# A change to a kernel

A Trainium2 kernel in Tile. Each change is traced through the code before it is run; then its result is given, and at the end why.

## The inputs

From the reference program:

~~~python
kernel_name = 'mk_sandwich_d1_jaxref_r4_da72ca'
_drawn_inputs = setup_inputs
def setup_inputs(seed: int=0):
    np.random.seed(seed)
    _w = jnp.asarray
    def _L0_attn_setup():
        import jax, jax.numpy as jnp
        import numpy as np
        DIM = 256
        DIM_HEAD = 64
        HEADS = DIM // DIM_HEAD
        B, N = (2, 512)
        LN_EPS = 1e-05
        RMS_EPS = 1e-08
        def _rmsnorm(x, gamma):
            d = x.shape[-1]
            norm = jnp.linalg.norm(x, axis=-1, keepdims=True) * d ** (-0.5)
            return x / jnp.maximum(norm, RMS_EPS) * gamma
        def _layernorm(x, gamma, beta):
            mu = jnp.mean(x, axis=-1, keepdims=True)
            var = jnp.var(x, axis=-1, keepdims=True)
            return (x - mu) * jax.lax.rsqrt(var + LN_EPS) * gamma + beta
        key = jax.random.key(seed)
        ks = jax.random.split(key, 8)
        s = DIM ** (-0.5)
        return {'x': jax.random.normal(ks[0], (B, N, DIM), dtype=jnp.float32), 'ln_gamma': jnp.ones((DIM,), jnp.float32), 'ln_beta': jnp.zeros((DIM,), jnp.float32), 'q_gamma': jnp.ones((DIM_HEAD,), jnp.float32), 'k_gamma': jnp.ones((DIM_HEAD,), jnp.float32), 'w_q': jax.random.normal(ks[1], (DIM, DIM), jnp.float32) * s, 'w_k': jax.random.normal(ks[2], (DIM, DIM), jnp.float32) * s, 'w_v': jax.random.normal(ks[3], (DIM, DIM), jnp.float32) * s, 'w_o': jax.random.normal(ks[4], (DIM, DIM), jnp.float32) * s, 'b_o': jnp.zeros((DIM,), jnp.float32)}
    _L0_attn_in = _L0_attn_setup()
    def _L0_ffn_setup():
        import jax, jax.numpy as jnp
        import numpy as np
        B, S, H, E = (2, 2048, 256, 8)
        SCALE = 0.5
        key = jax.random.key(seed)
        k1, k2 = jax.random.split(key)
        x = jax.random.normal(k1, (B, S, H), dtype=jnp.float32)
        gate_w = jax.random.normal(k2, (E, H), dtype=jnp.float32) * 0.02
        coeff = SCALE * (1.0 + 0.05 * jnp.arange(E, dtype=jnp.float32))
        expert_w = coeff[:, None, None] * jnp.eye(H, dtype=jnp.float32)
        return {'x': x, 'gate_w': gate_w, 'expert_w': expert_w}
    _L0_ffn_in = _L0_ffn_setup()
    _d = {'L0_attn_x': _L0_attn_in['x'], 'L0_attn_ln_gamma': _L0_attn_in['ln_gamma'], 'L0_attn_ln_beta': _L0_attn_in['ln_beta'], 'L0_attn_q_gamma': _L0_attn_in['q_gamma'], 'L0_attn_k_gamma': _L0_attn_in['k_gamma'], 'L0_attn_w_q': _L0_attn_in['w_q'], 'L0_attn_w_k': _L0_attn_in['w_k'], 'L0_attn_w_v': _L0_attn_in['w_v'], 'L0_attn_w_o': _L0_attn_in['w_o'], 'L0_attn_b_o': _L0_attn_in['b_o'], 'L0_ffn_gate_w': _L0_ffn_in['gate_w'], 'L0_ffn_expert_w': _L0_ffn_in['expert_w']}
    _x0 = _d['L0_attn_x']
    _d['L0_attn_x'] = jax.random.normal(jax.random.fold_in(jax.random.key(seed), 1), (2, 2048, 256), dtype=_x0.dtype)
    del _x0
    return _d
def setup_inputs(seed=0):
    import zlib
    import numpy as np
    out = dict(_drawn_inputs(seed))
    spreads = {'L0_attn_ln_gamma': (1.0, 0.2),
     'L0_attn_ln_beta': (0.0, 0.1),
     'L0_attn_q_gamma': (1.0, 0.2),
     'L0_attn_k_gamma': (1.0, 0.2),
     'L0_attn_b_o': (0.0, 0.1)}
    factors = {}
    for name, (base, spread) in spreads.items():
        noise = np.random.default_rng([zlib.crc32(name.encode()), seed]).standard_normal(out[name].shape)
        drawn = base * np.exp(spread * noise) if base else spread * noise
        out[name] = jnp.asarray(drawn.astype(out[name].dtype))
    for name, factor in factors.items():
        out[name] = (out[name] * factor).astype(out[name].dtype)
    return out
~~~

## The kernel

This version passes the check below. Parts that the changes do not touch are left out, as marked.

~~~python
from contextlib import ExitStack
import concourse.bass as bass
import concourse.tile as tile
from concourse import mybir
from concourse.masks import make_identity, make_upper_triangular
from concourse._compat import with_exitstack
F32 = mybir.dt.float32
I32 = mybir.dt.int32
U32 = mybir.dt.uint32
AF = mybir.ActivationFunctionType
ALU = mybir.AluOpType
AX = mybir.AxisListType
LN_EPS = 1e-5
RMS_EPS = 1e-8
GAMMA_MAX = 5.0
@with_exitstack
def kernel_body(
    ctx: ExitStack,
    tc: tile.TileContext,
    x: bass.AP,
    ln_gamma: bass.AP,
    ln_beta: bass.AP,
# ... lines 23 to 32 left out
):
    nc = tc.nc
    P = 128
    B, N, D = x.shape
    E = gate_w.shape[0]
    DH = q_gamma.shape[0]
    H = D // DH
    NCH = D // P
    NT = N // P
    NTT = B * NT
    KB = 512
    NKB = N // KB
    QT4 = KB // P
    XG = 4
    HP = P // DH
    const = ctx.enter_context(tc.tile_pool(name="const", bufs=1))
    store = ctx.enter_context(tc.tile_pool(name="store", bufs=1))
    x_f = x.rearrange("b n d -> (b n) d")
    out_f = out.rearrange("b n d -> (b n) d")
    xs = {}
    def load_x(g, pool, tag="xg", bufs=2):
        if pool:
            xs[g] = pool.tile([P, XG, D], F32, tag=tag, name=f"x{g}", bufs=bufs)
        else:
            xs[g] = xs[g - 2]
        nc.sync.dma_start(
            out=xs[g],
            in_=x_f[g * XG * P : (g + 1) * XG * P, :].rearrange("(c p) d -> p c d", p=P),
        )
    def x_tile(t):
        return xs[t // XG][:, t % XG, :]
    gq_all = const.tile([P, DH], F32, tag="gq_all", name="gq_all")
    gk_all = const.tile([P, DH], F32, tag="gk_all", name="gk_all")
# ... lines 66 to 68 left out
    def load_raw(raw, src, name, eng=nc.scalar):
        w = raw.tile([P, NCH, D], F32, tag="wraw", name=name)
        eng.dma_start(out=w, in_=src.rearrange("(c p) i -> p c i", p=P))
        return w
    g_ln = const.tile([P, NCH], F32, tag="g_ln", name="g_ln")
    b_ln = const.tile([P, NCH], F32, tag="b_ln", name="b_ln")
# ... lines 75 to 78 left out
    raw = early.enter_context(tc.tile_pool(name="raw_w", bufs=2))
    wq_raw = load_raw(raw, w_q, "wq_raw")
    wk_raw = load_raw(raw, w_k, "wk_raw")
    ident = const.tile([P, P], F32, tag="ident", name="ident")
    make_identity(nc, ident)
    eps = const.tile([P, 1], F32, tag="eps", name="eps")
    nc.gpsimd.memset(eps, LN_EPS)
    mhalf = const.tile([P, 2 * H], F32, tag="mhalf", name="mhalf")
    nc.gpsimd.memset(mhalf, -0.5)
    ones = const.tile([P, 1], F32, tag="ones", name="ones")
    nc.gpsimd.memset(ones, 1.0)
    eidx = const.tile([P, E], F32, tag="eidx", name="eidx")
    for e in range(E):
        nc.gpsimd.memset(eidx[:, e : e + 1], float(e - E))
    g_q = const.tile([P, 1], F32, tag="g_q", name="g_q")
    g_k = const.tile([P, 1], F32, tag="g_k", name="g_k")
# ... lines 95 to 97 left out
    bo = const.tile([P, D], F32, tag="bo", name="bo")
    nc.gpsimd.dma_start(out=bo, in_=b_o.partition_broadcast(P))
    gate_raw = const.tile([E, D], F32, tag="gate_raw", name="gate_raw")
    nc.gpsimd.dma_start(out=gate_raw, in_=gate_w)
    gqk = const.tile([P, DH], F32, tag="gqk", name="gqk")
    nc.vector.tensor_tensor(gqk, gq_all, gk_all, ALU.mult)
    gqk2 = const.tile([P, DH], F32, tag="gqk2", name="gqk2")
    nc.vector.tensor_tensor(gqk2, gqk, gqk, ALU.mult)
    gmx2 = const.tile([P, 1], F32, tag="gmx2", name="gmx2")
    nc.vector.tensor_reduce(gmx2, gqk2, AX.X, ALU.max)
    bounded = const.tile([P, 1], I32, tag="bounded", name="bounded")
    nc.vector.tensor_scalar(bounded, gmx2, GAMMA_MAX**2, None, ALU.is_le)
    bound = const.tile([P, 1], F32, tag="bound", name="bound")
    nc.scalar.activation(bound, gmx2, AF.Sqrt, scale=float(DH))
    nbound = const.tile([P, 1], F32, tag="nbound", name="nbound")
    nc.vector.tensor_scalar(nbound, bound, -1.0, None, ALU.mult)
    wqkT = const.tile([P, NCH, 2, D], F32, tag="wqkT", name="wqkT")
    wvT = const.tile([P, NCH, D], F32, tag="wvT", name="wvT")
    woT = const.tile([P, NCH, D], F32, tag="woT", name="woT")
    gateT = const.tile([P, NCH, E], F32, tag="gateT", name="gateT")
    def turn_weight(w, pt, dst):
        for ic in range(NCH):
            for oc in range(NCH):
                nc.tensor.transpose(
                    pt[:, ic * NCH + oc, :], w[:, oc, ic * P : (ic + 1) * P], ident
                )
        nc.vector.tensor_copy(dst, pt.rearrange("p (i o) c -> p i (o c)", i=NCH))
    psum_w = early.enter_context(
        tc.tile_pool(name="psum_w", bufs=2, space=bass.MemoryType.PSUM)
    )
    for i, (w, name) in enumerate(((wq_raw, "pt_wq"), (wk_raw, "pt_wk"))):
        pt = psum_w.tile([P, KB // P, P], F32, tag="ps_w", name=name)
        turn_weight(w, pt, wqkT[:, :, i, :])
    early.close()
    def turn_gate(pt):
        for ic in range(NCH):
            nc.tensor.transpose(
                pt[:, ic, :E], gate_raw[:, ic * P : (ic + 1) * P], ident[:E, :E]
            )
        nc.vector.tensor_copy(gateT, pt[:, :NCH, :E])
    def choose(small, pg, t, pick=None):
        top = small.tile([P, 1], F32, tag="top", name=f"top{t}")
        nc.vector.tensor_reduce(top, pg, AX.X, ALU.max)
        tied = small.tile([P, E], F32, tag="tied", name=f"tied{t}")
        nc.vector.scalar_tensor_tensor(tied, pg, top, eidx, ALU.is_equal, ALU.mult)
        first = small.tile([P, 1], F32, tag="first", name=f"first{t}")
        nc.vector.tensor_reduce(first, tied, AX.X, ALU.min)
        if pick is None:
            pick = small.tile([P, E], F32, tag="pick", name=f"pick{t}")
        nc.vector.tensor_scalar(pick, eidx, first, None, ALU.is_equal)
        return pick
    def bounded_path():
        psum = path.enter_context(
            tc.tile_pool(name="psum_b", bufs=1, space=bass.MemoryType.PSUM)
        )
        raw = path.enter_context(tc.tile_pool(name="raw_b", bufs=2))
        wv_raw = load_raw(raw, w_v, "wv_raw", nc.sync)
        wo_raw = load_raw(raw, w_o, "wo_raw", nc.sync)
        small = path.enter_context(tc.tile_pool(name="small_b", bufs=8))
        kv = path.enter_context(tc.tile_pool(name="kv", bufs=2))
# ... lines 158 to 167 left out
        wk = path.enter_context(tc.tile_pool(name="wk", bufs=2))
        route = path.enter_context(tc.tile_pool(name="route", bufs=1))
        dram = path.enter_context(
            tc.tile_pool(name="dram", bufs=1, space=bass.MemoryType.DRAM)
        )
        weTd = dram.tile([E, P, NCH, D], F32, tag="weTd", name="weTd")
        g_q8 = route.tile([P, 1], F32, tag="g_q8", name="g_q8")
        before = route.tile([P, P], F32, tag="before", name="before")
        allones = route.tile([P, P], F32, tag="allones", name="allones")
        col = route.tile([P, P], F32, tag="col", name="col")
        col128 = route.tile([P, NT + E], F32, tag="col128", name="col128")
        token = route.tile([P, NT], F32, tag="token", name="token")
        def four(ps):
            return ps.rearrange("p (a c) -> p a c", c=P)
        def turn_values():
            turn_weight(wv_raw, four(ps_m("pt_wv")), wvT)
            yield
        def turn_rest():
            nc.gpsimd.tensor_scalar(g_q8, g_q, DH**-0.5, None, ALU.mult)
            yield
            turn_weight(wo_raw, four(ps_m("pt_wo")), woT)
            turn_gate(four(ps_m("pt_gate")))
            yield
        def tables():
            make_upper_triangular(nc, before, 1.0, diag=False)
            nc.gpsimd.memset(allones, 1.0)
            for r, step, per_partition in ((col, 1, 0), (col128, P, 0), (token, P, 1)):
                nc.gpsimd.iota(
                    r,
                    [[step, r.shape[-1]]],
                    base=0,
                    channel_multiplier=per_partition,
                    allow_small_or_imprecise_dtypes=True,
                )
            yield
        def ps_m(name):
            return psum.tile([P, KB], F32, tag="ps_m", name=name, bufs=3)
        def ps_s(name):
            return psum.tile([P, HP, KB], F32, tag="ps_s", name=name, bufs=2)
        def rsqrt(dst, src, scale, shift, op):
            n = src.shape[-1]
            t = small.tile([P, 2 * H], F32, tag="rs_t", name="rs_t")
            nc.vector.tensor_scalar(t[:, :n], src, scale, shift, ALU.mult, op)
            nc.gpsimd.tensor_tensor(dst, t[:, :n], mhalf[:, :n], ALU.pow)
        def moments(src, name):
            st = small.tile([P, nc.vector.BN_STATS_DIM], F32, tag="st", name=f"st_{name}")
            nc.vector.bn_stats(st, src)
            mv = small.tile([P, nc.vector.BN_AGGR_DIM], F32, tag="mv", name=f"mv_{name}")
            nc.vector.bn_aggr(mv, st)
            rs = small.tile([P, 1], F32, tag="rs", name=f"rs_{name}")
            return mv, rs
        def norm(src, name, shift=None):
            mv, rs = moments(src, name)
            if shift is None:
                shift = small.tile([P, 1], F32, tag="shift", name=f"shift_{name}")
            if attending:
                rsqrt(rs, mv[:, 1:2], 1.0, LN_EPS, ALU.add)
                nc.gpsimd.tensor_scalar(shift, mv[:, 0:1], rs, -1.0, ALU.mult, ALU.mult)
            else:
                sd = small.tile([P, 1], F32, tag="sd", name=f"sd_{name}")
                nc.scalar.activation(sd, mv[:, 1:2], AF.Sqrt, bias=eps)
                nc.vector.reciprocal(rs, sd)
                nc.vector.tensor_scalar(shift, mv[:, 0:1], rs, -1.0, ALU.mult, ALU.mult)
            return rs, shift
        class Batch:
            def __init__(self, b):
                self.b = b
                self.QT = [None] * NKB
                self.done = set()
                self.KT = kv.tile([P, NCH, N], F32, tag="KT", name=f"KT{b}")
                self.V = kv.tile([P, NT, D], F32, tag="V", name=f"V{b}")
        def project(bt, t):
# ... lines 240 to 244 left out
            xn = wk.tile([P, D], F32, tag="xn", name=f"xn_{n}")
# ... lines 246 to 252 left out
            xnT = wk.tile([P, NCH, P], F32, tag="xnT", name=f"xnT_{n}")
# ... lines 254 to 272 left out
            for c in range(NCH):
                nc.tensor.matmul(
                    pv[:, :D],
                    xnT[:, c, :],
# ... lines 277 to 280 left out
            qk = wk.tile([P, 2 * D], F32, tag="qk", name=f"qk_{n}", bufs=4)
            nc.scalar.copy(qk, pqk)
            nc.scalar.copy(bt.V[:, t, :], pv[:, :D])
            sq = wk.tile([P, 2 * D], F32, tag="sq", name=f"sq_{n}", bufs=1)
            nc.scalar.activation(sq, qk, AF.Square)
            yield
            ss = small.tile([P, 2 * H], F32, tag="ss", name=f"ss_{n}")
# ... lines 288 to 290 left out
            rn = small.tile([P, 2 * H], F32, tag="rn", name=f"rn_{n}")
# ... lines 292 to 294 left out
            nc.vector.tensor_tensor(
                qk3, qk3, rn.unsqueeze(2).to_broadcast([P, 2 * H, DH]), ALU.mult
            )
            yield
            pt = ps_m(f"pt_qk{n}")
            for c in range(2 * NCH):
                nc.tensor.transpose(
                    pt[:, c * P : (c + 1) * P], qk[:, c * P : (c + 1) * P], ident
                )
            cols = bass.ts(t, P)
            qb, j = divmod(t, QT4)
            if bt.QT[qb] is None:
                bt.QT[qb] = kv.tile([P, NCH, KB], F32, tag="QT", name=f"QT{n}", bufs=NKB + 1)
            pt3 = pt.rearrange("p (c n) -> p c n", n=P)
            qt = bt.QT[qb][:, :, bass.ts(j, P)]
            nc.scalar.activation(
                bt.KT[:, :, cols], pt3[:, NCH : 2 * NCH, :], AF.Copy, scale=g_k
            )
            if bt.b == 0:
                nc.vector.tensor_scalar(qt, pt3[:, :NCH, :], g_q8, None, ALU.mult)
            else:
                nc.scalar.activation(qt, pt3[:, :NCH, :], AF.Copy, scale=g_q8)
            bt.done.add(t)
            yield
        def expert_weights(e):
            w = load_raw(raw, expert_w[e], f"we_raw{e}")
            yield
            yield
            wt = raw.tile([P, NCH, D], F32, tag="wraw", name=f"weT{e}")
            turn_weight(w, four(ps_m(f"pt_we{e}")), wt)
            nc.sync.dma_start(out=weTd[e], in_=wt)
            yield
        weD = None
        ring = None
        ring_free = [True] * (NT // NCH)
        def load_experts():
            nonlocal weD, ring
            ring = kv.tile([P, NT, D], F32, tag="V", name="ring")
            weD = kv.tile([P, NCH, E, D], F32, tag="KT", name="weD")
            for e in range(E):
                nc.sync.dma_start(out=weD[:, :, e, :], in_=weTd[e])
            yield
        class Group:
            def __init__(self, name, n):
                self.name, self.T, self.S, self.met = name, n, n + E - 1, 0
                self.picks = route.tile([P, n, E], F32, tag=f"picks{name}", name=f"picks{name}")
                self.pos = route.tile([P, n], U32, tag=f"pos{name}", name=f"pos{name}")
                self.src = route.tile([P, self.S], U32, tag=f"src{name}", name=f"src{name}")
                self.exp = route.tile([P, self.S], I32, tag=f"exp{name}", name=f"exp{name}")
                self.away = route.tile([P, n], F32, tag=f"away{name}", name=f"away{name}")
                rows = dict(x2=n * P, x2n=n * P, fn=self.S * P)
                for k, v in rows.items():
                    setattr(self, k, dram.tile([v, D], F32, tag=k + name, name=k + name))
        def order(gr):
            T, S, n = gr.T, gr.S, gr.name
            ps = ps_m(f"rank{n}")
            picks = gr.picks.rearrange("p t e -> p (t e)")
            nc.tensor.matmul(ps[:, : T * E], before, picks, start=True, stop=True)
            nc.tensor.matmul(ps[:, P : P + T * E], allones, picks, start=True, stop=True)
            rank = ps[:, : T * E].rearrange("p (t e) -> p t e", e=E)
            count = ps[:, P : P + T * E].rearrange("p (t e) -> p t e", e=E)
            def te(name):
                return wk.tile([P, NT, E], F32, tag="te", name=f"{name}{n}", bufs=3)[:, :T, :]
            upto = te("count")
            nc.vector.tensor_copy(upto, count)
            k = 1
            while k < T:
                more = te(f"upto{k}_")
                nc.vector.tensor_copy(more[:, :k, :], upto[:, :k, :])
# ... lines 364 to 368 left out
            over = wk.tile([P, E, NT], F32, tag="over", name=f"over{n}", bufs=1)[:, :, :T]
# ... lines 370 to 375 left out
            tiles = small.tile([P, E], F32, tag="tiles", name=f"tiles{n}")
# ... lines 377 to 379 left out
            while k < E:
                more = small.tile([P, E], F32, tag="tiles", name=f"end{k}_{n}")
# ... lines 382 to 385 left out
            start = small.tile([P, E], F32, tag="start", name=f"start{n}")
# ... lines 387 to 390 left out
            nc.vector.scalar_tensor_tensor(
                w, start.unsqueeze(1).to_broadcast([P, T, E]), float(P), w, ALU.mult, ALU.add
            )
            nc.vector.tensor_tensor(w, w, gr.picks, ALU.mult)
            pos = small.tile([P, NT], F32, tag="pos", name=f"posf{n}", bufs=1)[:, :T]
            nc.vector.tensor_reduce(pos, w, AX.X, ALU.add)
            nc.vector.tensor_copy(gr.pos, pos)
            yield
            sl = wk.tile([P, NT + E, E - 1], F32, tag="over", name=f"sl{n}", bufs=1)[:, :S, :]
# ... lines 400 to 405 left out
            exp = small.tile([P, NT + E], F32, tag="exp", name=f"expf{n}", bufs=1)[:, :S]
            nc.vector.tensor_reduce(exp, sl, AX.X, ALU.add)
            nc.vector.tensor_copy(gr.exp, exp)
            ge = wk.tile([P, NT, NT + E], F32, tag="ge", name=f"ge{n}", bufs=1)[:, :T, : S + 1]
            nc.vector.tensor_tensor(
                ge,
                pos.unsqueeze(2).to_broadcast([P, T, S + 1]),
                col128[:, : S + 1].unsqueeze(1).to_broadcast([P, T, S + 1]),
                ALU.is_ge,
            )
            tile_1 = small.tile([P, NT], F32, tag="t1", name=f"t1{n}", bufs=1)[:, :T]
            nc.vector.tensor_reduce(tile_1, ge, AX.X, ALU.add)
            row = small.tile([P, NT], F32, tag="row", name=f"row{n}", bufs=1)[:, :T]
            nc.vector.tensor_scalar(row, tile_1, -float(P), float(P), ALU.mult, ALU.add)
            nc.vector.tensor_tensor(row, row, pos, ALU.add)
            ids = wk.tile([P, NT, NT + E], F32, tag="ids", name=f"ids{n}", bufs=1)[:, :T, :S]
            nc.vector.tensor_tensor(ids, ge[:, :, :S], ge[:, :, 1:], ALU.subtract)
            nc.vector.tensor_tensor(
                ids, ids, token[:, :T].unsqueeze(2).to_broadcast([P, T, S]), ALU.mult
            )
            inrow = []
            for t in range(0, T, QT4):
                eq = wk.tile([P, 2 * D], F32, tag="qk", name=f"inrow{n}_{t}", bufs=4)
# ... lines 429 to 436 left out
            yield
            ps = ps_m(f"src{n}")
            for t in range(T):
                nc.tensor.matmul(
                    ps[:, :S],
                    inrow[t // QT4][:, t % QT4, :],
# ... lines 443 to 446 left out
            nc.vector.tensor_copy(gr.src, ps[:, :S])
            at = now + 1
            for j in range(S):
                at += 0.5 if at >= len(steps) // PAIR + lead else 1
                queue.append((at, early(places(gr, j))))
            for t in range(T):
                at += 0.5 if at >= len(steps) // PAIR + lead else 1
                queue.append((at + 4, early(collect(gr, t))))
            queue.sort(key=lambda q: q[0])
            yield
        def places(gr, j):
            n = f"{gr.name}{j}"
            xg = wk.tile([P, D], F32, tag="xgath", name=f"xg{n}", bufs=7)
            nc.gpsimd.indirect_dma_start(
                out=xg,
                out_offset=None,
                in_=gr.x2n[:, :],
                in_offset=bass.IndirectOffsetOnAxis(ap=gr.src[:, j : j + 1], axis=0),
                bounds_check=gr.T * P - 1,
                oob_is_err=False,
            )
            e = nc.values_load(
                gr.exp[0:1, j : j + 1],
                engines=[mybir.EngineType.SP],
                min_val=0,
                max_val=E - 1,
            )
            slot = j % (NT // NCH)
            assert ring_free[slot], "a tile of places that still needs its weights"
            ring_free[slot] = False
            w = ring[:, slot * NCH : (slot + 1) * NCH, :]
            nc.sync.dma_start(
                out=w, in_=weTd[bass.ds(e, 1)].rearrange("e p c d -> p (e c) d")
            )
            yield
            if attending:
                yield
            pt = ps_m(f"pt_g{n}")
            for c in range(NCH):
                nc.tensor.transpose(
                    pt[:, c * P : (c + 1) * P], xg[:, c * P : (c + 1) * P], ident
                )
            xT = wk.tile([P, NCH, P], F32, tag="xT", name=f"xT{n}", bufs=5)
            nc.scalar.copy(xT, pt[:, :D].rearrange("p (c n) -> p c n", n=P))
            yield
            pe = ps_m(f"pe{n}")
            for c in range(NCH):
                nc.tensor.matmul(
                    pe[:, :D], xT[:, c, :], w[:, c, :], start=(c == 0), stop=(c == NCH - 1)
                )
            ring_free[slot] = True
            f = wk.tile([P, D], F32, tag="fl", name=f"f{n}", bufs=5)
            nc.vector.tensor_tensor(f, pe[:, :D], xg, ALU.add)
            scale, shift = norm(f, f"f{n}")
            yield
            fn = wk.tile([P, D], F32, tag="fn", name=f"fn{n}")
            nc.scalar.activation(fn, f, AF.Identity, bias=shift, scale=scale)
            nc.sync.dma_start(out=gr.fn[j * P : (j + 1) * P, :], in_=fn)
            yield
        def collect(gr, t):
            n = f"{gr.name}{t}"
            rows = slice(t * P, (t + 1) * P)
            fn = wk.tile([P, D], F32, tag="fg", name=f"fg{n}")
            nc.gpsimd.indirect_dma_start(
                out=fn,
                out_offset=None,
                in_=gr.fn[:, :],
                in_offset=bass.IndirectOffsetOnAxis(ap=gr.pos[:, t : t + 1], axis=0),
                bounds_check=gr.S * P - 1,
                oob_is_err=False,
            )
            x2 = wk.tile([P, D], F32, tag="xr", name=f"x2g{n}")
            nc.sync.dma_start(out=x2, in_=gr.x2[rows, :])
            yield
            yield
            o = wk.tile([P, D], F32, tag="o", name=f"og{n}")
            nc.vector.scalar_tensor_tensor(
                o, x2, gr.away[:, t : t + 1], fn, ALU.add, ALU.add
            )
            tt = gr.first + t
            nc.sync.dma_start(out=out_f[tt * P : (tt + 1) * P, :], in_=o)
            yield
        def tokens(bt, qb, j, oTs, rts, gr):
            tt = bt.b * NT + qb * QT4 + j
            pys = ps_s(f"py{tt}")
            for c in range(NCH):
                for r in range(HP):
                    rows = slice(r * DH, (r + 1) * DH)
                    nc.tensor.matmul(
                        pys[:, r, c * D : (c + 1) * D],
                        oTs[c][rows, bass.ts(j, P)],
                        woT[rows, c, :],
                        start=True,
                        stop=True,
                    )
            y = bo
            for c in range(NCH):
                for r in range(HP):
                    z = wk.tile([P, D], F32, tag="y", name=f"y{tt}_{c}_{r}", bufs=3)
                    nc.vector.scalar_tensor_tensor(
# ... lines 547 to 549 left out
                        y,
                        ALU.mult,
                        ALU.add,
                    )
                    y = z
            xr = wk.tile([P, D], F32, tag="xr", name=f"xr{tt}")
            nc.sync.dma_start(out=xr, in_=x_f[tt * P : (tt + 1) * P, :])
            if gr:
                away = gr.away[:, tt - gr.first : tt - gr.first + 1]
            else:
                away = small.tile([P, 1], F32, tag="away", name=f"away{tt}")
            scale, _ = norm(y, f"z{tt}", away)
            yield
            x2 = wk.tile([P, D], F32, tag="x2", name=f"x2_{tt}", bufs=4)
            nc.vector.scalar_tensor_tensor(x2, y, scale, xr, ALU.mult, ALU.add)
            scale, shift = norm(x2, f"y{tt}")
            yield
            x2n = wk.tile([P, D], F32, tag="x2n", name=f"x2n{tt}", bufs=3)
            nc.scalar.activation(x2n, x2, AF.Identity, bias=shift, scale=scale)
            if gr:
                rows = slice((tt - gr.first) * P, (tt - gr.first + 1) * P)
                nc.sync.dma_start(out=gr.x2[rows, :], in_=x2)
                nc.sync.dma_start(out=gr.x2n[rows, :], in_=x2n)
            yield
            pt = ps_m(f"pt_f{tt}")
            for c in range(NCH):
                nc.tensor.transpose(
                    pt[:, c * P : (c + 1) * P], x2n[:, c * P : (c + 1) * P], ident
                )
            xT = wk.tile([P, NCH, P], F32, tag="xT", name=f"xT{tt}", bufs=5)
            nc.scalar.copy(xT, pt[:, :D].rearrange("p (c n) -> p c n", n=P))
            yield
            pg = ps_m(f"pg{tt}")
            for c in range(NCH):
                nc.tensor.matmul(
                    pg[:, :E],
                    xT[:, c, :],
                    gateT[:, c, :],
                    start=(c == 0),
                    stop=(c == NCH - 1),
                )
            pick = choose(small, pg[:, :E], tt, gr and gr.picks[:, tt - gr.first, :])
            yield
            if gr:
# ... lines 594 to 598 left out
            f = x2n
            EB = KB // D
            for g in range(E // EB):
                pe = ps_m(f"pe{tt}_{g}")
                for c in range(NCH):
                    nc.tensor.matmul(
                        pe,
                        xT[:, c, :],
                        weD[:, c, g * EB : (g + 1) * EB, :].rearrange("p e d -> p (e d)"),
                        start=(c == 0),
                        stop=(c == NCH - 1),
                    )
                for i in range(EB):
                    e = g * EB + i
                    tag = ("f", 2) if e < E - 1 else ("fl", 5)
                    z = wk.tile([P, D], F32, tag=tag[0], name=f"f{tt}_{e}", bufs=tag[1])
                    nc.vector.scalar_tensor_tensor(
                        z,
                        pe[:, i * D : (i + 1) * D],
                        pick[:, e : e + 1],
                        f,
                        ALU.mult,
                        ALU.add,
                    )
                    f = z
            scale, shift = norm(f, f"f{tt}")
            both = small.tile([P, 1], F32, tag="both", name=f"both{tt}")
            nc.gpsimd.tensor_tensor(both, shift, away, ALU.add)
            yield
            o = wk.tile([P, D], F32, tag="o", name=f"o{tt}")
            nc.vector.scalar_tensor_tensor(o, f, scale, x2, ALU.mult, ALU.add)
            nc.vector.tensor_scalar(o, o, both, None, ALU.add)
            nc.sync.dma_start(out=out_f[tt * P : (tt + 1) * P, :], in_=o)
            yield
        queue, running = [], []
        def early(g):
            firsts.add(g)
            return g
        firsts, begun = set(), {}
        def between(now):
            new = []
            while queue and queue[0][0] <= now:
                new.append(queue.pop(0)[1])
                if new[-1] in firsts:
                    next(new[-1])
            old = running[:]
            running.extend(new)
            due = old + [g for g in new if g not in firsts]
            begun.update((g, now) for g in new)
            if now < NT + 4:
# ... lines 649 to 653 left out
        for t in range(NT):
            queue.append((t, project(batches[0], t)))
        steps = [
            (b, qb, c, kc)
            for b in range(B)
            for qb in range(NKB)
            for c in range(NCH)
            for kc in range(NT)
        ]
        groups = []
        for name, first, n in (("A", 0, NT), ("B", NT, NT - QT4)):
            groups.append(Group(name, n))
            groups[-1].first = first
        queue.append((NT + NT * NKB + 4, load_experts()))
        queue.append((2, turn_values()))
        queue.append((3, turn_rest()))
        queue.append((NT + 4, tables()))
        PAIR = 2
        def fetch(g):
            load_x(g, None)
            yield
        def projected(t):
            return NT + 4 + 3 * t
        for t in range(NT):
            queue.append((projected(t), project(batches[1], t)))
        for g in range(2, NTT // XG):
            last = (g - 1) * XG - 1
            queue.append((last + 1 if last < NT else projected(last - NT) + 1, fetch(g)))
        for e in range(E):
            queue.append((NT + 2 * e, expert_weights(e)))
        queue.sort(key=lambda q: q[0])
        def ready(i):
            b, qb, c, kc = steps[i]
            return batches[b].done.issuperset({kc, *range(qb * QT4, (qb + 1) * QT4)})
        def scores(i):
            b, qb, c, kc = steps[i]
            bt = batches[b]
            s = ps_s(f"s{i}")
            for r in range(HP):
                rows = slice(r * DH, (r + 1) * DH)
                nc.tensor.matmul(
                    s[:, r, :],
                    bt.KT[rows, c, bass.ts(kc, P)],
                    bt.QT[qb][rows, c, :],
                    start=True,
                    stop=True,
                )
            p = wk.tile([P, HP, KB], F32, tag="p", name=f"p{i}", bufs=5)
            nc.scalar.activation(p, s, AF.Exp, bias=nbound)
            return p
        def block_sums(i, acc, rt):
            sm = ps_m(f"sm{i}")
            for r in range(HP):
                for j in range(QT4):
# ... lines 708 to 713 left out
                    )
            nc.vector.reciprocal(rt, sm[:, : HP * QT4])
            yield
        def add(i, p):
            nonlocal acc, first
            kc = steps[i][3]
            if kc == 0:
                first = p
            elif kc == 1:
                acc = wk.tile([P, HP, KB], F32, tag="acc", name=f"acc{i}", bufs=2)
                nc.vector.tensor_tensor(acc, first, p, ALU.add)
            else:
                nc.vector.tensor_tensor(acc, acc, p, ALU.add)
        def weigh(i, p):
            nonlocal po
            b, qb, c, kc = steps[i]
            if kc == 0:
                po = psum.tile([P, KB], F32, tag="ps_o", name=f"po{i}", bufs=1)
            for r in range(HP):
                h = c * HP + r
                nc.tensor.matmul(
                    po[r * DH : (r + 1) * DH, :],
                    batches[b].V[:, kc, h * DH : (h + 1) * DH],
# ... lines 737 to 739 left out
                )
        po = acc = first = None
        oTs, rts = [], []
        attending = True
        now = lead = 0
        while not all(ready(i) for i in range(PAIR)):
            between(now)
            now += 1
        held = [scores(i) for i in range(PAIR)]
        for g in range(len(steps) // PAIR):
            mine = range(g * PAIR, (g + 1) * PAIR)
            then = [i + PAIR for i in mine if i + PAIR < len(steps)]
            while not all(ready(i) for i in then):
                between(now)
                now += 1
            lead = now - g
            ahead = [scores(i) for i in then]
            for i, p in zip(mine, held):
                add(i, p)
# ... lines 759 to 762 left out
            held = ahead
            b, qb, c, kc = steps[mine[-1]]
            if kc == NT - 1:
                oT = wk.tile([P, KB], F32, tag="oT", name=f"oT{g}", bufs=4)
                nc.scalar.copy(oT, po)
                rt = small.tile([P, HP * QT4], F32, tag="rt", name=f"rt{g}")
# ... lines 769 to 771 left out
                if c == NCH - 1:
                    tt = b * NT + qb * QT4
                    gr = next((g for g in groups if g.first <= tt < g.first + g.T), None)
                    last = gr and tt + QT4 == gr.first + gr.T
                    gap = 2 if last else 4 if then else 1
                    for j in range(QT4):
                        queue.append(
                            (now + 1 + gap * j, tokens(batches[b], qb, j, oTs, rts, gr))
                        )
                    oTs, rts = [], []
                queue.sort(key=lambda q: q[0])
        attending = False
        while queue or running:
            between(now)
            now += 1
    def general_path():
        psum = path.enter_context(
            tc.tile_pool(name="psum_g", bufs=1, space=bass.MemoryType.PSUM)
        )
        raw = path.enter_context(tc.tile_pool(name="raw_g", bufs=2))
        small = path.enter_context(tc.tile_pool(name="small_g", bufs=4))
        gst = path.enter_context(tc.tile_pool(name="gst", bufs=1))
        weT = gst.tile([P, NCH, E, D], F32, tag="weT", name="weT")
# ... lines 795 to 797 left out
        def ps_s(name):
            return psum.tile([P, KB], F32, tag="ps_s", name=name, bufs=5)
        def ps_t(name):
            return psum.tile([P, KB // P, P], F32, tag="ps_t", name=name, bufs=2)
        def ps_o(name):
            return psum.tile([P, DH], F32, tag="ps_o", name=name, bufs=1)
# ... lines 804 to 806 left out
        def norm_scalars(src, name):
            st = small.tile([P, nc.vector.BN_STATS_DIM], F32, tag="st", name=f"st_{name}")
            nc.vector.bn_stats(st, src)
            mv = small.tile([P, nc.vector.BN_AGGR_DIM], F32, tag="mv", name=f"mv_{name}")
            nc.vector.bn_aggr(mv, st)
            sd = small.tile([P, 1], F32, tag="sd", name=f"sd_{name}")
            nc.scalar.activation(sd, mv[:, 1:2], AF.Sqrt, bias=eps)
            rs = small.tile([P, 1], F32, tag="rsd", name=f"rsd_{name}")
            nc.vector.reciprocal(rs, sd)
            return mv[:, 0:1], rs
        def layernorm(dst, src, name):
            mean, rs = norm_scalars(src, name)
            nc.vector.tensor_scalar(dst, src, mean, rs, ALU.subtract, ALU.mult)
        ys = [gst.tile([P, D], F32, tag=f"y{t}", name=f"y{t}") for t in range(NTT)]
        with ExitStack() as attn_ctx:
            kv = attn_ctx.enter_context(tc.tile_pool(name="kv", bufs=1))
            wk = attn_ctx.enter_context(tc.tile_pool(name="wk", bufs=2))
            def project(b):
                QT = kv.tile([P, NCH, N], F32, tag="QT", name=f"QT{b}")
                KT = kv.tile([P, NCH, N], F32, tag="KT", name=f"KT{b}")
                V = kv.tile([P, NT, D], F32, tag="V", name=f"V{b}")
                xns, qkns = {}, {}
                def norms(t):
                    n = f"{b}_{t}"
                    x1 = wk.tile([P, D], F32, tag="x1", name=f"x1_{n}")
                    layernorm(x1, x_tile(b * NT + t), f"a{n}")
                    xn = wk.tile([P, D], F32, tag="xn", name=f"xn_{n}")
                    layernorm(xn, x1, f"b{n}")
                    xns[t] = xn
                def products(t):
                    n = f"{b}_{t}"
                    xn = xns.pop(t)
                    pt = ps_t(f"pt_x{n}")
                    for c in range(NCH):
                        nc.tensor.transpose(pt[:, c, :], xn[:, c * P : (c + 1) * P], ident)
                    xnT = wk.tile([P, NCH, P], F32, tag="xnT", name=f"xnT_{n}")
                    for c in range(NCH):
# ... lines 844 to 869 left out
                    sq = wk.tile([P, 2 * D], F32, tag="sq", name=f"sq_{n}", bufs=1)
                    nc.scalar.activation(sq, pqk, AF.Square)
                    ss = small.tile([P, 2 * H], F32, tag="ss", name=f"ss_{n}")
# ... lines 873 to 875 left out
                    sc = small.tile([P, 2 * H], F32, tag="sc", name=f"sc_{n}")
# ... lines 877 to 879 left out
                    nr = small.tile([P, 2 * H], F32, tag="nr", name=f"nr_{n}")
                    nc.scalar.activation(nr, sc, AF.Sqrt)
                    rn = small.tile([P, 2 * H], F32, tag="rn", name=f"rn_{n}")
                    nc.vector.reciprocal(rn, nr)
                    qkn = wk.tile([P, 2 * D], F32, tag="qkn", name=f"qkn_{n}")
# ... lines 885 to 919 left out
            def attend(b, QT, KT, V):
                osbs = {}
                def scores(qt, h):
# ... lines 923 to 926 left out
                    mx4 = small.tile([P, NKB], F32, tag="mx4", name=f"mx4_{n}")
# ... lines 928 to 938 left out
                    nmx = small.tile([P, 1], F32, tag="nmx", name=f"nmx_{n}")
                    nc.vector.tensor_reduce(nmx, mx4, AX.X, ALU.max, negate=True)
                    p = wk.tile([P, N], F32, tag="p", name=f"p_{n}")
                    sum4 = small.tile([P, NKB], F32, tag="sum4", name=f"sum4_{n}")
# ... lines 943 to 951 left out
                def values(qt, h, p, sum4):
                    n = f"{b}_{qt}_{h}"
                    G = KB // P
                    pT = wk.tile([P, NT, P], F32, tag="pT", name=f"pT_{n}", bufs=1)
                    po = ps_o(f"po{n}")
                    def weigh(g):
                        for j in range(G):
                            kc = g * G + j
                            nc.tensor.matmul(
                                po,
                                pT[:, kc, :],
                                V[:, kc, h * DH : (h + 1) * DH],
                                start=(kc == 0),
                                stop=(kc == NT - 1),
                            )
# ... lines 967 to 977 left out
                    tot = small.tile([P, 1], F32, tag="tot", name=f"tot_{n}")
                    nc.vector.tensor_reduce(tot, sum4, AX.X, ALU.add)
                    rt = small.tile([P, 1], F32, tag="rt", name=f"rt_{n}")
                    nc.vector.reciprocal(rt, tot)
                    if h == 0:
                        osbs[qt] = wk.tile([P, D], F32, tag="osb", name=f"osb_{b}_{qt}")
# ... lines 984 to 986 left out
                def project_out(qt):
# ... lines 988 to 992 left out
                    oT = wk.tile([P, NCH, P], F32, tag="oT", name=f"oT_{n}")
# ... lines 994 to 1015 left out
        ffn = path.enter_context(tc.tile_pool(name="ffn", bufs=3))
        x2s, x2ns, banks, picks, fs = {}, {}, {}, {}, {}
        def residual(t):
            zn = ffn.tile([P, D], F32, tag="zn", name=f"zn{t}")
            layernorm(zn, ys[t], f"z{t}")
            x2 = ffn.tile([P, D], F32, tag="x2", name=f"x2_{t}", bufs=5)
            nc.gpsimd.tensor_tensor(x2, x_tile(t), zn, ALU.add)
            x2n = ffn.tile([P, D], F32, tag="x2n", name=f"x2n{t}")
            layernorm(x2n, x2, f"y{t}")
            x2s[t], x2ns[t] = x2, x2n
        def experts(t):
# ... lines 1027 to 1029 left out
            xT = ffn.tile([P, NCH, P], F32, tag="xT", name=f"xT{t}")
# ... lines 1031 to 1037 left out
            EB = KB // D
# ... lines 1039 to 1050 left out
        def combine(t):
            f = x2ns.pop(t)
            pick = picks.pop(t)
            EB = KB // D
            for e in range(E):
                g = ffn.tile([P, D], F32, tag="f", name=f"f{t}_{e}", bufs=4)
# ... lines 1057 to 1067 left out
        def finish(t):
            fn = ffn.tile([P, D], F32, tag="fn", name=f"fn{t}")
            layernorm(fn, fs.pop(t), f"f{t}")
            o = ffn.tile([P, D], F32, tag="o", name=f"o{t}")
            nc.gpsimd.tensor_tensor(o, x2s.pop(t), fn, ALU.add)
            nc.sync.dma_start(out=out_f[t * P : (t + 1) * P, :], in_=o)
# ... lines 1074 to 1087 left out
_INS = [
# ... lines 1089 to 1101 left out
_OUTS = [((2, 2048, 256), "float32")]
def kernel(**inputs):
# ... lines 1104 to 1110 left out
    for name in _INS:
        a = _np.ascontiguousarray(inputs[name])
        arrays[f"in_{name}_dram"] = a
        args.append(nc.dram_tensor(f"in_{name}_dram", a.shape, _mybir.dt.from_np(a.dtype), kind="ExternalInput").ap())
    for i, (shape, dtype) in enumerate(_OUTS):
        dt = _mybir.dt.from_np(_np.dtype(dtype))
        args.append(nc.dram_tensor(f"out_{i}_dram", shape, dt, kind="ExternalOutput").ap())
# ... lines 1118 to 1123 left out
~~~

## The check

Each version is built for the chip and then run in the instruction-level simulator with its race detector on. The run must end, and the outputs must be finite and agree with the reference within bounds. A version can fail by a data race, a semaphore race, a deadlock, NaN or inf, wrong values, a read of memory that it has not written, or a refusal by the build. The simulator fills memory that was never written with NaN and refuses most reads of bytes that still belong to an earlier tile. Tile gives a tile its slot at its first write; tiles of one tag take their slots in the order in which the code first writes them, while other ready work may be reordered; a deadlock over slots is found when the kernel is built.

## Change 1, to the kernel above

~~~diff
--- before.py
+++ after.py
@@ -337,6 +337,7 @@
         class Group:
             def __init__(self, name, n):
                 self.name, self.T, self.S, self.met = name, n, n + E - 1, 0
+                self.left = self.S
                 self.picks = route.tile([P, n, E], F32, tag=f"picks{name}", name=f"picks{name}")
                 self.pos = route.tile([P, n], U32, tag=f"pos{name}", name=f"pos{name}")
                 self.src = route.tile([P, self.S], U32, tag=f"src{name}", name=f"src{name}")
@@ -486,7 +487,7 @@
                 nc.tensor.transpose(
                     pt[:, c * P : (c + 1) * P], xg[:, c * P : (c + 1) * P], ident
                 )
-            xT = wk.tile([P, NCH, P], F32, tag="xT", name=f"xT{n}", bufs=5)
+            xT = wk.tile([P, NCH, P], F32, tag="xT", name=f"xT{n}", bufs=4)
             nc.scalar.copy(xT, pt[:, :D].rearrange("p (c n) -> p c n", n=P))
             yield
             pe = ps_m(f"pe{n}")
@@ -495,33 +496,38 @@
                     pe[:, :D], xT[:, c, :], w[:, c, :], start=(c == 0), stop=(c == NCH - 1)
                 )
             ring_free[slot] = True
-            f = wk.tile([P, D], F32, tag="fl", name=f"f{n}", bufs=5)
+            gr.left -= 1
+            f = wk.tile([P, D], F32, tag="fl", name=f"f{n}", bufs=6)
             nc.vector.tensor_tensor(f, pe[:, :D], xg, ALU.add)
             scale, shift = norm(f, f"f{n}")
             yield
-            fn = wk.tile([P, D], F32, tag="fn", name=f"fn{n}")
-            nc.scalar.activation(fn, f, AF.Identity, bias=shift, scale=scale)
-            nc.sync.dma_start(out=gr.fn[j * P : (j + 1) * P, :], in_=fn)
-            yield
+            nc.scalar.activation(f, f, AF.Identity, bias=shift, scale=scale)
+            nc.sync.dma_start(out=gr.fn[j * P : (j + 1) * P, :], in_=f)
+            yield
+        free = []
         def collect(gr, t):
             n = f"{gr.name}{t}"
-            rows = slice(t * P, (t + 1) * P)
-            fn = wk.tile([P, D], F32, tag="fg", name=f"fg{n}")
+            if attending:
+                z = wk.tile([P, 2 * D], F32, tag="fg", name=f"fg{n}")
+            else:
+                if not free:
+                    qt = kv.tile([P, NCH, KB], F32, tag="QT", name=f"fg{n}", bufs=NKB + 1)
+                    free.extend(qt[:, c, :] for c in range(NCH))
+                z = free.pop(0)
+            o, x2 = z[:, :D], z[:, D:]
             nc.gpsimd.indirect_dma_start(
-                out=fn,
+                out=o,
                 out_offset=None,
                 in_=gr.fn[:, :],
                 in_offset=bass.IndirectOffsetOnAxis(ap=gr.pos[:, t : t + 1], axis=0),
                 bounds_check=gr.S * P - 1,
                 oob_is_err=False,
             )
-            x2 = wk.tile([P, D], F32, tag="xr", name=f"x2g{n}")
-            nc.sync.dma_start(out=x2, in_=gr.x2[rows, :])
-            yield
-            yield
-            o = wk.tile([P, D], F32, tag="o", name=f"og{n}")
+            nc.sync.dma_start(out=x2, in_=gr.x2[t * P : (t + 1) * P, :])
+            yield
+            yield
             nc.vector.scalar_tensor_tensor(
-                o, x2, gr.away[:, t : t + 1], fn, ALU.add, ALU.add
+                o, x2, gr.away[:, t : t + 1], o, ALU.add, ALU.add
             )
             tt = gr.first + t
             nc.sync.dma_start(out=out_f[tt * P : (tt + 1) * P, :], in_=o)
@@ -564,7 +570,11 @@
             nc.vector.scalar_tensor_tensor(x2, y, scale, xr, ALU.mult, ALU.add)
             scale, shift = norm(x2, f"y{tt}")
             yield
-            x2n = wk.tile([P, D], F32, tag="x2n", name=f"x2n{tt}", bufs=3)
+            if gr:
+                x2n = wk.tile([P, D], F32, tag="x2n", name=f"x2n{tt}")
+            else:
+                kept = wk.tile([P, HP, KB], F32, tag="p", name=f"kept{tt}", bufs=5)
+                x2n, last = kept[:, 0, :D], kept[:, 0, D:]
             nc.scalar.activation(x2n, x2, AF.Identity, bias=shift, scale=scale)
             if gr:
                 rows = slice((tt - gr.first) * P, (tt - gr.first + 1) * P)
@@ -576,7 +586,10 @@
                 nc.tensor.transpose(
                     pt[:, c * P : (c + 1) * P], x2n[:, c * P : (c + 1) * P], ident
                 )
-            xT = wk.tile([P, NCH, P], F32, tag="xT", name=f"xT{tt}", bufs=5)
+            if gr:
+                xT = wk.tile([P, NCH, P], F32, tag="xT", name=f"xT{tt}", bufs=4)
+            else:
+                xT = kept[:, 1, :D].rearrange("p (c n) -> p c n", n=P)
             nc.scalar.copy(xT, pt[:, :D].rearrange("p (c n) -> p c n", n=P))
             yield
             pg = ps_m(f"pg{tt}")
@@ -596,39 +609,41 @@
                     queue.append((now, order(gr)))
                     queue.sort(key=lambda q: q[0])
                 return
+            while any(gr.left for gr in groups):
+                yield
             f = x2n
             EB = KB // D
-            for g in range(E // EB):
-                pe = ps_m(f"pe{tt}_{g}")
-                for c in range(NCH):
-                    nc.tensor.matmul(
-                        pe,
-                        xT[:, c, :],
-                        weD[:, c, g * EB : (g + 1) * EB, :].rearrange("p e d -> p (e d)"),
-                        start=(c == 0),
-                        stop=(c == NCH - 1),
-                    )
-                for i in range(EB):
-                    e = g * EB + i
-                    tag = ("f", 2) if e < E - 1 else ("fl", 5)
-                    z = wk.tile([P, D], F32, tag=tag[0], name=f"f{tt}_{e}", bufs=tag[1])
-                    nc.vector.scalar_tensor_tensor(
-                        z,
-                        pe[:, i * D : (i + 1) * D],
-                        pick[:, e : e + 1],
-                        f,
-                        ALU.mult,
-                        ALU.add,
-                    )
-                    f = z
+            for e in range(E):
+                if e % (HP * EB) == 0:
+                    if e:
+                        yield
+                    pes = ps_s(f"pe{tt}_{e}").rearrange("p r (e d) -> p r e d", d=D)
+                    for r in range(HP):
+                        for c in range(NCH):
+                            nc.tensor.matmul(
+                                pes[:, r].rearrange("p e d -> p (e d)"),
+                                xT[:, c, :],
+                                weD[:, c, e + r * EB : e + (r + 1) * EB, :].rearrange(
+                                    "p e d -> p (e d)"
+                                ),
+                                start=(c == 0),
+                                stop=(c == NCH - 1),
+                            )
+                z = last
+                if (e + 1) % (HP * EB):
+                    z = wk.tile([P, D], F32, tag="f", name=f"f{tt}_{e}")
+                nc.vector.scalar_tensor_tensor(
+                    z, pes[:, e // EB % HP, e % EB, :], pick[:, e : e + 1], f, ALU.mult, ALU.add
+                )
+                f = z
             scale, shift = norm(f, f"f{tt}")
             both = small.tile([P, 1], F32, tag="both", name=f"both{tt}")
             nc.gpsimd.tensor_tensor(both, shift, away, ALU.add)
             yield
-            o = wk.tile([P, D], F32, tag="o", name=f"o{tt}")
-            nc.vector.scalar_tensor_tensor(o, f, scale, x2, ALU.mult, ALU.add)
-            nc.vector.tensor_scalar(o, o, both, None, ALU.add)
-            nc.sync.dma_start(out=out_f[tt * P : (tt + 1) * P, :], in_=o)
+            nc.scalar.activation(f, f, AF.Identity, bias=both, scale=scale)
+            yield
+            nc.vector.tensor_tensor(f, f, x2, ALU.add)
+            nc.sync.dma_start(out=out_f[tt * P : (tt + 1) * P, :], in_=f)
             yield
         queue, running = [], []
         def early(g):
@@ -773,7 +788,7 @@
                     tt = b * NT + qb * QT4
                     gr = next((g for g in groups if g.first <= tt < g.first + g.T), None)
                     last = gr and tt + QT4 == gr.first + gr.T
-                    gap = 2 if last else 4 if then else 1
+                    gap = 1 if last else 4 if then else 1
                     for j in range(QT4):
                         queue.append(
                             (now + 1 + gap * j, tokens(batches[b], qb, j, oTs, rts, gr))
~~~

### Trace

**1. Hunks in order.**
- `Group` gains `self.left = self.S`, a Python counter.
- `places`: `xT` goes from 5 to 4 slots and `gr.left -= 1` is added. `fl` goes from 5 to 6 slots, tag `fn` disappears, and the normalisation writes `f` in place.
- `collect`: one two-half buffer `z`, from tag `fg` ([P, 512]) while attending, else half of a `QT` tile in `kv`. Tag `o` goes, and the sum is in place.
- `tokens`: grouped tokens take `x2n` from 2 slots and `xT` from 4. Ungrouped ones take `kept` from tag `p`, cut into `x2n`, `last` and `xT`.
- Ungrouped expert part: a wait on `gr.left`, PSUM from `ps_s` instead of `ps_m`, sums in `f` and `last`, and a finish split over ScalarE and VectorE.
- `gap` for a group's last block goes from 2 to 1.

**2. Constants.** P=128, D=256, N=2048, NT=16, NTT=32, NCH=2, KB=512, NKB=4, QT4=4, HP=2, E=8. Group A covers tiles 0–15 with S=23. Group B covers 16–27 with S=19. Ungrouped tokens are 28–31.

**3. Does the wait on `left` end?** `while any(gr.left for gr in groups): yield` runs in tokens 28–31. Each `places` decrements once, and `order` queues `for j in range(S)`, so 23 and 19 decrements bring both counters to 0. The inner `gr` belongs to the generator expression and does not disturb the outer one. The driver loop `while queue or running` keeps stepping. `places` never needs tokens 28–31: its inputs come from group B tokens, which return before this wait. The held tiles are `x2` (4 of 4), `kept` (4 of 5), `pick` and `away` (4 of 8 each). `places` takes `xgath`, `xT`, `fl`, `ps_m` and short-lived `small` tags, none of those held. The wait ends.

**4. Is `kept` legal against the score tiles?** Ungrouped tokens are queued only at the final `g`, where `then` is empty and `held = ahead` is empty. No later `p` tile is asked for, and the old ones lose their last reader in `add` and `weigh`. Four `kept` tiles fit five slots. Layout per partition: `kept[:, 0, :D]` is x2n, `kept[:, 0, D:]` is `last`, `kept[:, 1, :D]` is xT viewed as (2, 128). These are disjoint. `kept[:, 1, D:]` is never written and no printed line reads it.

**5. Expert loop by hand.** At e=0, `pes` is [P, 2, 2, 256] on two banks. r=0 uses `weD` experts 0–1, r=1 experts 2–3; each output is 512 fp32, exactly one bank, with start at c=0 and stop at c=1. The Trainium skill, on the PSUM page, limits one matmul output to one bank and lets `first_mm` clear that bank only; the two groups are in different banks and run one after the other.
- Readers: e=0 uses [0,0], e=1 [0,1], e=2 [1,0], e=3 [1,1], from `e // EB % HP, e % EB`.
- At e=4 a fresh `pes` covers experts 4–7, and the indices repeat.
- Destinations: e=0,1,2 take `f` tiles, e=3 takes `last`. e=4 reads `last` into an `f` tile, and e=7 overwrites `last` with e=6's tile as input. The value of e=3 has been consumed by then.

Across the yield only `last` is live, so the two `f` slots suffice: e=2 reuses e=0's slot after e=1 read it. VectorE gets one PSUM input per instruction, since `f` and `pick` are in SBUF. `ps_s` still has two slots of two banks. With three `ps_m` and one `ps_o`, that is eight banks, unchanged.

**6. The finish.** `activation(f, f, Identity, bias=both, scale=scale)` gives f·scale + shift + away, then `x2` is added. This equals the removed formula f·scale + x2 + both. `norm` read `f` earlier, in tracked order. `scale` comes from an 8-slot tag and is read one round later; four tokens with a few last places stay within that. `both` is written once before its read.

**7. `places` in place.** `f` is written from PSUM plus `xg`, read by `bn_stats`, rewritten by ScalarE, then sent by DMA. Bias and scale are [P, 1] as before. The number of yields is unchanged, so the round of the write to `gr.fn` is unchanged too.

**8. Can `collect` gather before the last `fn` write is traced?** An attending place popped at round k writes `fn` at k+4; the first collect is queued at k+1+4. After attention, a place at k+0.5 pops at k+1 and writes at k+4, while the collect pops at k+5. Trouble would need half-steps while still attending. With `gap` 1, group B's last block ends at g=111. Its tokens finish about ten rounds later and `order` takes a few more, so places start near 127+lead. They pass 128+lead, where half-steps begin, and the last one falls well after attention ends at 127+lead. Group A's places run on whole steps. Closed by `if at >= len(steps) // PAIR + lead`.

**9. `collect` buffers.** While attending, `fg` has two slots. Collect t+2 is first written in the pop phase of the round where collect t has its last read, so the new write precedes it in the code. Is that a cycle? The sum for t needs only gather t, its `x2` load and `gr.away`, none of which needs t+2's slot. Ready work on other engines, the sum on VectorE among it, may go ahead of the waiting gather, so there is no cycle.

After attention, group B's 12 collects need six `QT` tiles with five slots. At two collects per round each tile lives three or four rounds, and tile 6 comes after tile 1's halves have finished. No new `QT` from `project` is due then, and the older ones end with the last `scores`. The halves `z[:, :D]` and `z[:, D:]` are 256 each, both fully loaded before the sum. Its output equals its second input exactly, so elementwise order is safe; the formula is x2 + away + fn as before.

**10. Does `gap` 1 upset ring or slots?** In one round the older token moves first: token j transposes `x2n` before token j+1 writes its own, so two slots work. `xr` (2 slots) is read a round after its load, also before the next pair needs it. The ring: eight slots, two places per round, and place j+8 arrives four rounds later. Weights are released at round 2 or 3 after the pop, so `assert ring_free[slot]` holds. Group A's places end before B's begin, by about 25 rounds. `load_experts` is queued at 84. With lead near 20, A's last tokens begin about there and `order` follows several rounds later. The exact lead depends partly on omitted lines of `between`.

**11. Space.** Per partition: `fn` −2 KiB, `o` −2, `x2n` −1, `xT` −1, `fl` +1, `fg` +2, which is −3 KiB. Nothing grows overall.

**12. Weighing.** No fault survives. The riskiest new access is the reuse of `QT` slots by `collect`, closed by `if attending:` keeping it out until every score has been issued. Next is `kept` in the `p` slots, closed by the ungrouped tokens being queued only at the final step. What remains open is the omitted scheduling in `between` and `order`. The forecast is a pass.

Verdict before the run: it passes the check (chance of passing: 87 in 100).

### Result

The version passed the check.

## Why change 1 passed

A near version deadlocked:

~~~text
DeadlockException: Deadlock detected!
Tile f29_1_7512 (needed by I-7513, InstTensorScalarPtr from kernel.py::634) is waiting for a slot of tag 'f' of pool 'wk' (bufs=2); all of that tag's slots are held by f28_3_7503, f29_0_7510.
Tile pe31_0_7531 (needed by I-7532, InstMatmult from kernel.py::622) is waiting for a slot of tag 'ps_s' of pool 'psum_b' (bufs=2); all of that tag's slots are held by pe29_0_7505, pe30_0_7518.
If the tiles on a line above must be live at the same time, raise bufs= for their tag or give some of them another tag.
  line 1132, in kernel: with _tile.TileContext(nc) as tc:
~~~

From that version to this one (the hunks that bear on the fault; 2 others are left out):

~~~diff
--- before.py
+++ after.py
@@ -630,5 +631,5 @@
                             )
                 z = last
-                if e < E - 1:
+                if (e + 1) % (HP * EB):
                     z = wk.tile([P, D], F32, tag="f", name=f"f{tt}_{e}")
                 nc.vector.scalar_tensor_tensor(
~~~

The weakest place is the ungrouped expert loop. Tokens 28–31 all wait on `while any(gr.left for gr in groups)`, so they leave it in one round and run their first halves, experts 0–3, in turn before any second half. Only two `f` slots and two `ps_s` slots serve all four. The line that keeps this right is `if (e + 1) % (HP * EB):`, which sends experts 3 and 7 to `last` inside each token's own `kept` tile. No `f` tile then lives across the yield at e=4.

The near version had `if e < E - 1:`, so expert 3 took an `f` slot. The message shows `f28_3_7503` and `f29_0_7510` holding both, with `f29_1_7512` waiting. The reader of `f28_3` is expert 4 of token 28, which needs a new `ps_s` tile first written after `pe31_0`. `pe31_0` waits for a slot held by `pe29_0_7505` or `pe30_0_7518`: the remaining readers of the first need `f29_1`, and those of the second need `f` tiles first written after it. The cycle closes.

The deciding rule, from the check's statement and borne out by the message, is that tiles of one tag take slots in code order. The changed `gap` and the `collect` buffers appear nowhere in this cycle.

On a chip. No chip run of this version is shown, and a pass in the simulator leaves that open.

The trace in hindsight. The forecast was right. Step 5 decided it: "Across the yield only `last` is live, so the two `f` slots suffice" is the property the near version lacked. It was checked for a single token; the four tokens leaving the wait in one round, with two `ps_s` slots among them, were not walked through, and step 12 ranked the `QT` reuse as riskier. Steps 8 and 10 rested on omitted scheduling lines, with "lead near 20" a guess. The result settles the build's doubts over slots, `assert ring_free[slot]` and the order of `fn` writes and gathers for this schedule in the simulator.

To carry over. When a yield splits a chain of pooled tiles and several generators can resume in the same round, check which tiles stay live across that yield, and count the slots of every tag over all the generators in code order.
